# A change to a kernel

A Trainium2 kernel in raw Bass. Each change is traced through the code before it is run; then its result is given, and at the end why.

## The inputs

From the reference program:

~~~python
kernel_name = 'mk_xattn_ffn_d4_seqx_r8_e5bb70'
~~~

The reference program's inputs, by name, type and shape:

~~~text
x: float32 [8, 56, 128]
ctx_1024: float32 [8, 1500, 128]
mask_BxSxS2_bf0: bool [8, 56, 1500]
mask_SxS2_bk0: bool [56, 1500]
mask_BxS2_bk1: bool [8, 1500]
L0_xattn_Wq: float32 [128, 128]
L0_xattn_bq: float32 [128]
L0_xattn_Wk: float32 [128, 128]
L0_xattn_bk: float32 [128]
L0_xattn_Wv: float32 [128, 128]
L0_xattn_bv: float32 [128]
L0_xattn_Wo: float32 [128, 128]
L0_xattn_bo: float32 [128]
L0_ffn_ln1_w: float32 [128]
L0_ffn_ln1_b: float32 [128]
L0_ffn_ln2_w: float32 [128]
L0_ffn_ln2_b: float32 [128]
L0_ffn_w_qkv: float32 [128, 384]
L0_ffn_b_qkv: float32 [384]
L0_ffn_w_o: float32 [128, 128]
L0_ffn_b_o: float32 [128]
L0_ffn_w_gate: float32 [128, 8]
L0_ffn_w1: float32 [8, 128, 512]
L0_ffn_b1: float32 [8, 512]
L0_ffn_w2: float32 [8, 512, 128]
L0_ffn_b2: float32 [8, 128]
L1_xattn_W_Q: float32 [128, 128]
L1_xattn_W_K: float32 [128, 128]
L1_xattn_W_V: float32 [128, 128]
L1_xattn_W_O: float32 [128, 128]
L1_ffn_router_w: float32 [8, 128]
L1_ffn_w1: float32 [8, 512, 128]
L1_ffn_b1: float32 [8, 512]
L1_ffn_w2: float32 [8, 128, 512]
L1_ffn_b2: float32 [8, 128]
L2_xattn_Wq: float32 [128, 128]
L2_xattn_bq: float32 [128]
L2_xattn_Wk: float32 [128, 128]
L2_xattn_bk: float32 [128]
L2_xattn_Wv: float32 [128, 128]
L2_xattn_bv: float32 [128]
L2_xattn_Wo: float32 [128, 128]
L2_xattn_bo: float32 [128]
L2_ffn_sim_matrix: float32 [128, 16]
L2_ffn_gates: float32 [16]
L2_ffn_q_proj: float32 [16, 128, 64]
L2_ffn_k_proj: float32 [16, 128, 64]
L2_ffn_v_proj: float32 [16, 128, 64]
L2_ffn_o_proj: float32 [16, 64, 128]
L3_xattn_wq: float32 [16, 8, 8]
L3_xattn_bq: float32 [16, 8]
L3_xattn_wk: float32 [16, 8, 8]
L3_xattn_bk: float32 [16, 8]
L3_xattn_wv: float32 [16, 8, 8]
L3_xattn_bv: float32 [16, 8]
L3_xattn_wo: float32 [128, 128]
L3_xattn_bo: float32 [128]
L3_ffn_rw1: float32 [128, 128]
L3_ffn_rb1: float32 [128]
L3_ffn_rw2: float32 [128, 8]
L3_ffn_rb2: float32 [8]
L3_ffn_we1: float32 [8, 128, 512]
L3_ffn_be1: float32 [8, 512]
L3_ffn_we2: float32 [8, 512, 128]
L3_ffn_be2: float32 [8, 128]
~~~

## The kernel

This version passes the check below. Parts that the changes do not touch are left out, as marked.

~~~python
from contextlib import ExitStack
import concourse.bass as bass
from concourse import mybir
import numpy as np
F32 = mybir.dt.float32
F16 = mybir.dt.float16
BF16 = mybir.dt.bfloat16
U8 = mybir.dt.uint8
ALU = mybir.AluOpType
ACT = mybir.ActivationFunctionType
AX = mybir.AxisListType
P = 128
B, S, D = 8, 56, 128
H, DH = 16, 8
KV = 1500
KT = 12
KK = KV // KT
KPAD = 1504
L = 4
G = L * B
T = 2 * S
NT = B // 2
# ... lines 23 to 29 stand in the diff
SLOTS = 3
MASKED = (1, 2)
# ... lines 32 to 63 stand in the diff
    for g in range(G):
        if g % B == 0:
# ... lines 66 to 73 left out
def phase_steps(phase):
# ... lines 75 to 77 left out
    if kind == "affine":
        return {"dve": ["mul", "add"]}
    if kind == "turn":
        return {"pe": ["turned"], "act": ["copied"]}
# ... lines 82 to 91 stand in the diff
            pe += [f"h{e + 1}"] * (e + 1 < E) + [f"y{e}"]
        softmax = ["max", "shift", "sum", "recip", "probs"] * (n != 2)
# ... lines 94 to 106 left out
    return {"pe": ["sim2", "logits"] + [f"p{p}_{t}" for p in range(EP) for t in range(NT)] + ["qk_turned", "s", "t", "o"]
# ... lines 108 to 113 left out
            + ["masked", "smax", "sshift", "ssum", "srecip", "o"] + [f"mix{t}" for t in range(NT)] + ["added"]}
def program_order():
# ... lines 116 to 124 stand in the diff
            ln, turn = ln + 2, turn + 1
        seq.append(("turn", turn))
        turn += 1
# ... lines 128 to 142 left out
def build(nc, a, out):
# ... lines 144 to 146 left out
    with ExitStack() as ctx:
        def sb(name, shape, dt):
            return ctx.enter_context(nc.sbuf_tensor(name, shape, dt))
        def sem(name):
            return ctx.enter_context(nc.semaphore(name))
        ps = ctx.enter_context(nc.psum_tensor("ps", [P, 8, 512], F32))
        BANK_PV, BANK_AUX, N_AUX = 4, 5, 3
        ctxT = sb("ctxT", [P, 3, KV], F32)
        khi = sb("khi", [P, 2, KV], F16)
        klo = sb("klo", [P, 2, KV], F16)
        kq = sb("kq", [P, 2, QUADS, KPAD], F16)
        v_aug = sb("v_aug", [P, 2, KT, 8, 32], F32)
# ... lines 159 to 173 stand in the diff
        mask_t = sb("mask_t", [P, B, KT, S], BF16)
        keep = sb("keep", [P, TOK], F32)
        weights = sb("weights", [P, 5120], F32)
        big1 = sb("big1", [P, 4, TOK], F32)
        big2 = sb("big2", [P, 4, TOK], F32)
        big3 = weights[:, 3072:3072 + 4 * TOK].rearrange("p (a c) -> p a c", a=4)
        big0 = probs[:, :, :].rearrange("p a c -> p (a c)").rearrange("p (a c) -> p a c", a=4)
        kvw = sb("kvw", [P, L, 256], F32)
# ... lines 182 to 190 stand in the diff
        ones_b = sb("ones_b", [P, P], BF16)
        ones_f = sb("ones_f", [P, P], F32)
        bm16 = sb("bm16", [P, H], F16)
# ... lines 194 to 200 left out
        qnf = sb("qnf", [P, TOK], F32)
        qn16 = sb("qn16", [P, TOK], F16)
# ... lines 203 to 209 left out
        rw1 = sb("rw1", [P, D], F32)
        rb1 = sb("rb1", [P, 1], F32)
        b1 = sb("b1", [P, 3, E, FC], F32)
        b2 = sb("b2", [E, 3, D], F32)
        wg = sb("wg", [P, 3, E], F32)
        fw = sb("fw", [P, 4 * D], F32)
        fb = sb("fb", [P, 2], F32)
# ... lines 217 to 228 stand in the diff
        xw_in = sem("xw_in")
        weights_in = [sem(f"weights_in{i}") for i in range(SLOTS)]
        gated_in = sem("gated_in")
        mask_in = [sem(f"mask_in{i}") for i in range(2)]
        consts_ready = sem("consts_ready")
        pool_ready = sem("pool_ready")
        aux_filled = sem("aux_filled")
        khi_done = sem("khi_done")
        klo_done = sem("klo_done")
        v_done = sem("v_done")
        smax_done = sem("smax_done")
# ... lines 240 to 247 stand in the diff
        exp_done = sem("exp_done")
        pv_done = sem("pv_done")
# ... lines 250 to 255 stand in the diff
        pe_step, act_step, dve_step, pool_step = (steps[w] for w in ("pe", "act", "dve", "pool"))
        block = ctx.enter_context(nc.Block())
        def after(eng, who, phase, step):
# ... lines 259 to 264 stand in the diff
            per = [len([k for k in range(E) if k % SLOTS == s]) for s in range(SLOTS)]
            return 16 * (mi * per[e % SLOTS] + e // SLOTS + 1)
        def prior(ph, kind):
            seq = program_order()
            return [p for p in seq[:seq.index(ph)] if p[0] == kind][-1]
        def turn_sources():
# ... lines 271 to 277 stand in the diff
        mixed_t = ((o_all[:, 0, :], o_all[:, 1, :]), (yT[:, :], qnf[:, :]))
        s_buf = big0[0:T, 3, :]
# ... lines 280 to 286 stand in the diff
        @block.sync
        def _(sp):
# ... lines 289 to 313 stand in the diff
                    sp.wait_ge(scores_done, KT * (g - 1))
                else:
# ... lines 316 to 321 left out
            def load_mask(g):
                if masks_before(g) > 2:
# ... lines 324 to 336 stand in the diff
                    after(sp, "pe", former, f"f{NT - 1}" if l == 3 else "b2")
                if mi is None:
# ... lines 339 to 344 left out
                for g in range(l * B, (l + 1) * B):
                    if g + 3 < G:
                        sp.wait_ge(v_done, 3 * (g + 1))
                        sp.dma_start(ctxT[:, g % 3, :], a["ctxT"][(g + 3) % B]).then_inc(ctx_in[g % 3], 16)
# ... lines 349 to 362 left out
        def _(pool):
# ... lines 364 to 374 left out
            for ph in program_order():
# ... lines 376 to 378 left out
                elif kind == "gated":
                    after(pool, "dve", ph, "sim2_max")
                    nc.gpsimd.tensor_tensor(sim2[:, 2, :], sim2[:, 1, :], mhalf[:, 0:E2], ALU.pow).then_inc(pool_step, 1)
                    after(pool, "dve", ph, "y2_max")
                    nc.gpsimd.tensor_tensor(s1[:, 1, :], s1[:, 0, :], mhalf[0:T, 0:NT], ALU.pow).then_inc(pool_step, 1)
                elif kind == "self":
                    after(pool, "dve", ph, "k")
                    for t in range(NT):
                        if t:
                            after(pool, "pe", ph, f"s{t - 1}")
                        nc.gpsimd.tensor_tensor(big3.rearrange("p a c -> p (a c)").rearrange("p (h k) -> p h k", h=H),
                                                keep[:, t * T:(t + 1) * T].unsqueeze(1).broadcast_to([P, H, T]),
# ... lines 391 to 412 stand in the diff
        @block.tensor
        def _(pe):
            mm = nc.tensor.matmul
            def gated_pe(pe, ph):
                after(pe, "dve", ph, "sim2")
                after(pe, "act", prior(ph, "turn"), "copied")
                mm(ps[:, 1, 0:E2], ones_f[:, :], sim2[:, 0, :], start=True, stop=True).then_inc(pe_step, 1)
# ... lines 420 to 437 left out
                for t in range(NT):
                    cols = slice(t * T, (t + 1) * T)
# ... lines 440 to 450 left out
                def turn_mixed(t):
                    after(pe, "dve", ph, f"mix{t}")
                    for half in range(2):
                        if t >= 2:
                            after(pe, "act", ph, f"m{t - 2}{'ab'[half]}")
                        for c in range(4):
                            src = mixed[t % 2][:, (4 * half + c) * P:(4 * half + c + 1) * P]
# ... lines 458 to 468 left out
            def wait_evacuated(item):
                kind, g, i = item
                if kind == "K":
                    pe.wait_ge(khi_done, KS * g + i + 1)
                    pe.wait_ge(klo_done, KS * g + i + 1)
# ... lines 474 to 480 stand in the diff
                    pe.wait_ge(mrow_done, 2 * g + i + 1)
            def side(item):
                kind, g, i = item
                l, bk = g // B, bank(item)
                if place[item] >= N_AUX:
                    wait_evacuated(items[place[item] - N_AUX])
                if kind == "K":
                    if i == 0:
                        pe.wait_ge(ctx_in[g % 3], 16 * (g // 3 + 1))
                    last = mm(ps[:, bk, 0:KP], kvw[:, l, 0:D], ctxT[:, g % 3, i * KP:(i + 1) * KP], start=True, stop=True)
                elif kind == "V":
                    for j in range(4):
                        kt = 4 * i + j
                        last = mm(ps[0:KK, bk, j * D:(j + 1) * D], ctxT[:, g % 3, kt * KK:(kt + 1) * KK],
                                  kvw[:, l, D:2 * D], start=True, stop=True)
# ... lines 496 to 518 stand in the diff
                if kt == 0:
                    pe.wait_ge(kq_in[g % 2], 16 * 12 * (g // 2 + 1))
                    pe.wait_ge(qb_done, g + 1)
                    pe.wait_ge(mrow_done, 2 * (g + 1))
                if n >= 2:
                    pe.wait_ge(exp_done, n - 1)
                masked = g // B in MASKED
                for quad in range(QUADS):
                    dst = ps[:, 2 * (kt % 2) + quad // 2, (quad % 2) * 224:(quad % 2 + 1) * 224]
# ... lines 528 to 548 left out
            def attention(l):
                for g in range(l * B, (l + 1) * B):
# ... lines 551 to 554 left out
                    for kt, slot in enumerate(aux_slots(g)):
# ... lines 556 to 569 left out
                        values(g, kt, 1)
                side(("D", (l + 1) * B - 1, 0))
# ... lines 572 to 578 stand in the diff
            for ph in program_order():
                kind, n = ph
                if kind == "turn":
                    src, before = src_of_turn[n]
                    after(pe, "dve", before, "add" if before[0] == "affine" else "norm")
                    for t in range(NT):
# ... lines 585 to 592 stand in the diff
                    last.then_inc(pe_step, 1)
                elif kind == "q":
                    pe.wait_ge(xw_in, 16 * (n + 1))
                    after(pe, "act", prior(ph, "turn"), "copied")
                    mm(ps[:, 4, 0:TOK], xw[:, 0:D], yT[:, :], start=True, stop=True).then_inc(pe_step, 1)
                    for quad in range(QUADS):
                        last = mm(ps[:, quad, 0:TOK], xw[:, D * (1 + quad):D * (2 + quad)], yT[:, :], start=True, stop=True)
# ... lines 600 to 612 stand in the diff
                        mm(ps[:, 1, 0:TOK], rw1[:, :], yT[:, :], start=True, stop=True).then_inc(pe_step, 1)
                        after(pe, "act", ph, "r1")
# ... lines 615 to 650 left out
                    after(pe, "dve", ph, f"acc{E - 2}")
                    for t in range(NT):
# ... lines 653 to 658 stand in the diff
                    for t in range(NT):
                        last = mm(ps[0:T, 3, t * D:(t + 1) * D], yT[:, t * T:(t + 1) * T], fw[:, 2 * D:3 * D], start=True, stop=True)
# ... lines 661 to 701 left out
        def _(act):
            A = nc.scalar.activation
            def side(item):
                kind, g, i = item
                bk = bank(item)
# ... lines 707 to 709 left out
                if kind == "K":
                    if g >= 2 and i == 0:
                        act.wait_ge(kq_in[g % 2], 16 * 12 * (g // 2))
                    A(khi[:, g % 2, i * KP:(i + 1) * KP], ps[:, bk, 0:KP], ACT.Identity,
                      bias=xb[:, g // B, 0:1]).then_inc(khi_done, 1)
                elif kind == "V":
                    if g >= 2 and i == 0:
                        act.wait_ge(pv_done, KT * (g - 1))
# ... lines 718 to 728 stand in the diff
                        for item in head_items(g):
                            side(item)
                    for kt, slot in enumerate(aux_slots(g)):
# ... lines 732 to 735 left out
                        A(probs[0:KK, kt % 2, :].rearrange("p (a c) -> p a c", a=2),
                          ps[0:KK, 2 * (kt % 2):2 * (kt % 2) + 2, 0:448], ACT.Exp).then_inc(exp_done, 1)
# ... lines 738 to 743 left out
            for ph in program_order():
                kind, n = ph
                if kind == "turn":
# ... lines 747 to 755 stand in the diff
                    if n == 2:
                        act.wait_ge(const_in, 16 * N_CONST)
                        after(act, "pe", ph, "r1")
                        A(hbuf_T[:, :], ps[:, 1, 0:TOK], ACT.Silu, bias=rb1[:, 0:1]).then_inc(act_step, 1)
                        after(act, "dve", ph, "gap")
                        A(s1[:, 8, :], s1[:, 7, :], ACT.Exp).then_inc(act_step, 1)
                    else:
                        after(act, "dve", ph, "shift")
                        A(sm[:, 2, 0:32], sm[:, 1, 0:32], ACT.Exp).then_inc(act_step, 1)
                    act.wait_ge(const_in, 16 * N_CONST)
# ... lines 766 to 803 left out
        def _(dve):
            V = nc.vector
            TT, TS, STT = V.tensor_tensor, V.tensor_scalar, V.scalar_tensor_tensor
            def self_dve(dve, ph):
                V = nc.vector
                TT, TS, STT = V.tensor_tensor, V.tensor_scalar, V.scalar_tensor_tensor
# ... lines 810 to 843 left out
            def gated_dve(dve, ph, top2):
                V = nc.vector
                TT, TS, STT = V.tensor_tensor, V.tensor_scalar, V.scalar_tensor_tensor
# ... lines 847 to 932 left out
            def side(item):
                kind, g, i = item
                bk = bank(item)
                if kind == "K":
                    dve.wait_ge(khi_done, KS * g + i + 1)
                    if g >= 2 and i == 0:
                        dve.wait_ge(kq_in[g % 2], 16 * 12 * (g // 2))
                    STT(klo[:, g % 2, i * KP:(i + 1) * KP], ps[:, bk, 0:KP], xb[:, g // B, 0:1],
                        khi[:, g % 2, i * KP:(i + 1) * KP], ALU.add, ALU.subtract).then_inc(klo_done, 1)
                elif kind == "D":
# ... lines 943 to 972 stand in the diff
                if g:
                    dve.wait_ge(o_done, g)
                pv = ps[:, BANK_PV, 0:2 * T].rearrange("p (r h s) -> p r h s", r=2, h=2)
                TS(oc_t[:, :, :], pv[:, :, 0, :], cst[:, C_SEL:C_SEL + 1], None, ALU.mult).then_inc(oc_half, 1)
# ... lines 977 to 979 left out
            def attention(l):
                for g in range(l * B, (l + 1) * B):
# ... lines 982 to 984 left out
                    for kt, slot in enumerate(aux_slots(g)):
                        for _, item in slot:
# ... lines 987 to 992 stand in the diff
                def v(i):
                    return sm[:, i, 0:NT * n_e].rearrange("p (t e) -> p t e", e=n_e)
# ... lines 995 to 997 left out
                V.reduce_max(s1[:, 2, :], p, AX.X).then_inc(dve_step, 1)
# ... lines 999 to 1001 left out
                TT(v(5), v(3), rank, ALU.mult).then_inc(dve_step, 1)
# ... lines 1003 to 1019 left out
            def moe(ph, n):
# ... lines 1021 to 1044 left out
                else:
# ... lines 1046 to 1062 left out
                    TT(v(11), v(9), v(10), ALU.mult).then_inc(dve_step, 1)
                    did("cp")
                    TT(v(8), v(11), one(9), ALU.mult).then_inc(dve_step, 1)
                did("W")
                if n != 1:
                    TT(x[:, :, :], x[:, :, :], (hbuf if n == 0 else y)[:, :, :], ALU.add).then_inc(dve_step, 1)
                    did("base")
                for e in range(E):
                    after(dve, "pe", ph, f"y{e}")
                    for t in range(NT):
# ... lines 1073 to 1097 stand in the diff
                if kind == "ln":
                    src, dst = ln_io(n)
# ... lines 1100 to 1107 left out
                    TS(ve[:, :], mv[:, :, 1], 1e-5, None, ALU.add).then_inc(dve_step, 1)
# ... lines 1109 to 1113 left out
                elif kind == "affine":
                    w, b = (R_LN1W, R_LN1B) if n == 0 else (R_LN2W, R_LN2B)
                    TT(z[:, :, :], z[:, :, :], rows[:, w, :].unsqueeze(1).broadcast_to([T, NT, D]), ALU.mult).then_inc(dve_step, 1)
                    after(dve, "dve", ph, "mul")
                    TT(z[:, :, :], z[:, :, :], rows[:, b, :].unsqueeze(1).broadcast_to([T, NT, D]), ALU.add).then_inc(dve_step, 1)
                elif kind == "count":
# ... lines 1120 to 1154 stand in the diff
                elif kind == "moe":
                    moe(ph, n)
# ... lines 1157 to 1160 left out
def kernel(**inputs):
# ... lines 1162 to 1181 left out
    xw = np.zeros((L, P, 7 * D), f4)
    xb = np.zeros((P, L, 8), f4)
    rows = np.zeros((R_N, D), f4)
    for l, (wq, wk, wv, wo, bq, bk, bv, bo) in enumerate(layers):
# ... lines 1186 to 1188 left out
        for quad in range(QUADS):
# ... lines 1190 to 1198 left out
    rows[R_LN1W], rows[R_LN1B] = f["L0_ffn_ln1_w"], f["L0_ffn_ln1_b"]
    rows[R_LN2W], rows[R_LN2B] = f["L0_ffn_ln2_w"], f["L0_ffn_ln2_b"]
    rows[R_FBO], rows[R_FBV] = f["L0_ffn_b_o"], f["L0_ffn_b_qkv"][2 * D:]
# ... lines 1202 to 1204 left out
    cst = np.zeros((P, C_W), f4)
# ... lines 1206 to 1210 left out
    cst[:, C_SEL:C_SEL + 2] = p[:, None] % 16 // DH == np.arange(2)
    q, k = np.arange(T)[:, None], np.arange(T)[None, :]
# ... lines 1213 to 1219 stand in the diff
    mask = f["mask_BxSxS2_bf0"]
    tri = f["mask_SxS2_bk0"]
# ... lines 1222 to 1224 left out
        return np.concatenate([w1, w2], axis=2)
# ... lines 1226 to 1228 left out
    b1 = np.stack([f["L0_ffn_b1"], f["L1_ffn_b1"], f["L3_ffn_be1"]]).reshape(3, E, FC, P).transpose(3, 0, 1, 2)
    b2 = np.stack([f["L0_ffn_b2"], f["L1_ffn_b2"], f["L3_ffn_be2"]], axis=1)
    wg = np.stack([f["L0_ffn_w_gate"], f["L1_ffn_router_w"].T, f["L3_ffn_rw2"]], axis=1)
# ... lines 1232 to 1252 left out
~~~

## The check

Each version is built for the chip and then run in the instruction-level simulator with its race detector on. The run must end, and the outputs must be finite and agree with the reference within bounds. A version can fail by a data race, a semaphore race, a deadlock, NaN or inf, wrong values, a read of memory that it has not written, or a refusal by the build. The simulator fills memory that was never written with NaN and refuses most reads of bytes that still belong to an earlier tile.

## Change 1, to the kernel above

~~~diff
--- before.py
+++ after.py
@@ -23,7 +23,6 @@
 TOK = B * S
 QUADS, HQ = 4, 4
 HC = H * S
-CH = HC // P
 KS = 3
 KP = KV // KS
 E, F, FC = 8, 512, 4
@@ -32,32 +31,38 @@
 MASK = -32768.0
 NEG = -(2.0 ** 100)
 E2, HD2 = 16, 64
-C_ID, C_PERM, C_BM, C_M4, C_SEL, C_BLK, C_CAU, C_RANK, C_HOT = 0, 128, 256, 272, 276, 278, 390, 502, 518
-C_W = C_HOT + HC
+C_ID, C_PERM, C_BM, C_M4, C_SEL, C_BLK, C_CAU, C_RANK, C_W = 0, 128, 256, 272, 276, 278, 390, 502, 518
 R_LN1W, R_LN1B, R_LN2W, R_LN2B, R_BO, R_FBO, R_FBV, R_RB2, R_GATE = 0, 1, 2, 3, 4, 8, 9, 10, 11
 R_N = 12
 BEFORE, BETWEEN, HALFWAY = range(3)
+def chunk(g):
+    return 2 * S if g // B in MASKED else P
+def chunks(g):
+    return HC // chunk(g)
+def maxima_before(g):
+    return sum(KS * chunks(k) for k in range(g))
 def aux_slots(g):
     slots = [[] for _ in range(KT)]
     if (g + 1) % B:
-        n = 0
+        n, total = 0, KS * chunks(g + 1)
         for s in range(10):
-            for where in (BEFORE, HALFWAY) if s else (BEFORE, BETWEEN, HALFWAY):
+            for where in (BEFORE, HALFWAY) if s >= total - 20 else (BEFORE, BETWEEN, HALFWAY):
                 slots[s].append((where, ("S", g + 1, n)))
                 n += 1
-        slots[10] += [(BETWEEN, ("M", g + 1, 0)), (HALFWAY, ("M", g + 1, 1))]
+        assert n == total
+        slots[10] += [(BETWEEN, ("M", g + 1, 0)), (BETWEEN, ("M", g + 1, 1))]
     if g % B:
         slots[1].append((BETWEEN, ("D", g - 1, 0)))
-    slots[3].append((BETWEEN, ("V", g, 1)))
-    slots[6].append((BETWEEN, ("V", g, 2)))
+    slots[2].append((BETWEEN, ("V", g, 1)))
+    slots[5].append((BETWEEN, ("V", g, 2)))
     if g + 1 < G:
-        slots[11].append((HALFWAY, ("V", g + 1, 0)))
+        slots[11].append((BEFORE, ("V", g + 1, 0)))
     if g + 2 < G:
-        for i, s in enumerate((5, 8, 10)):
+        for i, s in enumerate((6, 8, 10)):
             slots[s].append((BETWEEN if s < 10 else BEFORE, ("K", g + 2, i)))
     return [sorted(slot, key=lambda entry: entry[0]) for slot in slots]
 def head_items(g):
-    return [("S", g, n) for n in range(CH * KS)] + [("M", g, 0), ("M", g, 1)]
+    return [("S", g, n) for n in range(chunks(g) * KS)] + [("M", g, 0), ("M", g, 1)]
 FIRST_ITEMS = [("K", 0, i) for i in range(KS)] + [("V", 0, 0)] + [("K", 1, i) for i in range(KS)]
 def all_items():
     items = list(FIRST_ITEMS)
@@ -82,10 +87,11 @@
     if kind == "count":
         return {"pe": ["count"], "dve": ["keep"]}
     if kind == "q":
-        return {"pe": ["qn", "q"], "act": ["hi", "hi_lo"],
-                "dve": ["qnf"] * (n == 2) + ["q16", "scaled"] + ["kept"] * (n == 2) + ["lo"]}
+        return {"pe": ["qn", "q"], "act": ["scaled", "hi0", "hi_lo0", "hi1", "hi_lo1"],
+                "pool": ["kept0"] * (n == 2) + ["lo0"] + ["kept1"] * (n == 2) + ["lo1"],
+                "dve": ["sbias"] + ["qnf"] * (n == 2) + ["q16", "with_bo"]}
     if kind == "out":
-        return {"dve": ["biased", "with_bo", "added"], "pe": ["projected"]}
+        return {"dve": ["added"], "pe": ["projected"]}
     if kind == "moe":
         pe = ["r1"] * (n == 2) + ["gate", "h0"]
         for e in range(E):
@@ -116,9 +122,7 @@
     seq = []
     turn = ln = moe = 0
     for l in range(L):
-        if l in MASKED:
-            seq.append(("count", l))
-        seq += [("ln", ln), ("turn", turn), ("q", l), ("out", l), ("ln", ln + 1)]
+        seq += [("ln", ln)] + [("count", l)] * (l in MASKED) + [("turn", turn), ("q", l), ("out", l), ("ln", ln + 1)]
         ln, turn = ln + 2, turn + 1
         if l == 0:
             seq += [("ln", ln), ("affine", 0), ("turn", turn), ("self", 0), ("ln", ln + 1), ("affine", 1)]
@@ -159,15 +163,16 @@
         probs = sb("probs", [P, 2, HC], F32)
         qn = sb("qn", [P, 2, H, S], F16)
         qb = sb("qb", [P, 2, QUADS, HQ, S], F16)
-        mx_part = sb("mx_part", [P, 2, CH, KS], F32)
-        mx = sb("mx", [P, 2, 8], F32)
+        mx_part = sb("mx_part", [P, 2, 8, KS], F32)
+        mx = sb("mx", [P, 2, 8], F16)
+        masked_scores = sb("masked_scores", [T, 2, KP], F32)
         oc_t = sb("oc_t", [P, 2, S], F32)
         oc = sb("oc", [P, 2, S], F32)
         rden = sb("rden", [P, 2, S], F32)
         o_all = sb("o_all", [P, 2, TOK], F32)
-        mask_u8 = sb("mask_u8", [S, 2, KV], U8)
-        tri_u8 = sb("tri_u8", [S, KV], U8)
-        mask_q = sb("mask_q", [P, 2, KV], BF16)
+        mask_u8 = sb("mask_u8", [T, 2, KV], U8)
+        tri_u8 = sb("tri_u8", [T, KV], U8)
+        mask_q = sb("mask_q", [T, 2, KV], BF16)
         maskT_u8 = sb("maskT_u8", [P, B, KT, S], U8)
         triT_u8 = sb("triT_u8", [P, KT, S], U8)
         padT_u8 = sb("padT_u8", [P, B, KT], U8)
@@ -182,9 +187,8 @@
         xw = sb("xw", [P, 7 * D], F32)
         xb = sb("xb", [P, L, 8], F32)
         rows = sb("rows", [T, R_N, D], F32)
-        cst = sb("cst", [P, C_W - HC], F32)
-        hot_f = big1[:, 0:2, :].rearrange("p a c -> p (a c)")
-        hot = sb("hot", [P, HC], BF16)
+        cst = sb("cst", [P, C_W], F32)
+        id16 = sb("id16", [P, P], F16)
         id_mask = sb("id_mask", [P, P], BF16)
         id_b = sb("id_b", [P, P], BF16)
         blk_b = sb("blk_b", [P, T], BF16)
@@ -217,12 +221,14 @@
         sim = sb("sim", [P, E2], F32)
         sim2 = sb("sim2", [P, 4, E2], F32)
         sumh = sb("sumh", [T, 4, H], F32)
+        sbias = sb("sbias", [P, 4], F32)
         ident = cst[:, C_ID:C_ID + P]
         perm = cst[:, C_PERM:C_PERM + P]
         qs = big1
         qv = big2[:, 0:2, :].rearrange("p a c -> p (a c)").bitcast(F16).rearrange("p (a c) -> p a c", a=4)
         qv_hi = big2[:, 2:4, :].rearrange("p a c -> p (a c)").bitcast(F16).rearrange("p (a c) -> p a c", a=4)
         ctx_in = [sem(f"ctx_in{i}") for i in range(3)]
+        cst_in = sem("cst_in")
         const_in = sem("const_in")
         kvw_in = sem("kvw_in")
         x_in = sem("x_in")
@@ -240,8 +246,10 @@
         mx_done = sem("mx_done")
         mrow_done = sem("mrow_done")
         kq_in = [sem(f"kq_in{i}") for i in range(2)]
+        first_qn_done = sem("first_qn_done")
         qn_done = sem("qn_done")
         qb_done = sem("qb_done")
+        maskq_half = sem("maskq_half")
         maskq_done = sem("maskq_done")
         maskt_done = sem("maskt_done")
         scores_done = sem("scores_done")
@@ -250,6 +258,7 @@
         oc_half = sem("oc_half")
         oc_done = sem("oc_done")
         rden_done = sem("rden_done")
+        o_half = sem("o_half")
         o_done = sem("o_done")
         out_done = sem("out_done")
         steps = {w: sem(f"{w}_step") for w in ("pe", "act", "dve", "pool")}
@@ -259,6 +268,8 @@
             eng.wait_ge(steps[who], at[(who, phase, step)])
         def bank(item):
             return BANK_AUX + place[item] % N_AUX
+        def q_scale(l):
+            return float(D) ** -0.5 if l == 2 else float(DH) ** -0.5
         def masks_before(g):
             return sum(1 for k in range(g + 1) if k // B in MASKED)
         def weights_count(mi, e):
@@ -271,7 +282,7 @@
             seq, out_ = program_order(), []
             for i, p in enumerate(seq):
                 if p[0] == "turn":
-                    q = seq[i - 1]
+                    q = [r for r in seq[:i] if r[0] != "count"][-1]
                     out_.append(("z" if q[0] == "affine" else "y", q))
             return out_
         mixed = (big0[0:T, :, :].rearrange("p a c -> p (a c)")[:, 0:E2 * HD2], weights[0:T, 4096:5120])
@@ -280,7 +291,7 @@
         hbuf_T = keep
         qkv = big1[0:T, :, :].rearrange("p a c -> p (a c)")[:, 0:768].rearrange("p (t c) -> p t c", t=NT)
         N_FILLS = 7
-        N_CONST = 15
+        N_CONST = 14
         def ln_io(n):
             lns = [(x, y), (x, y), (y, z), (hbuf, z)] + [(x, y)] * 6
             return lns[n]
@@ -289,25 +300,19 @@
             sp.dma_start(kvw[:, :, :], a["kvw"]).then_inc(kvw_in, 16)
             sp.dma_start(ctxT[:, 0, :], a["ctxT"][0]).then_inc(ctx_in[0], 16)
             sp.dma_start(xb[:, :, :], a["xb"]).then_inc(kvw_in, 16)
-            sp.dma_start(cst[:, :], a["cst"][:, 0:C_W - HC]).then_inc(const_in, 16)
+            sp.dma_start(cst[:, :], a["cst"]).then_inc(cst_in, 16)
             sp.dma_start(x[:, :, :], a["x"].rearrange("(t p) d -> p t d", p=T)).then_inc(x_in, 16)
             sp.dma_start(ctxT[:, 1, :], a["ctxT"][1]).then_inc(ctx_in[1], 16)
-            sp.dma_start(hot_f, a["cst"][:, C_W - HC:C_W]).then_inc(const_in, 16)
-            sp.dma_start(ctxT[:, 2, :], a["ctxT"][2]).then_inc(ctx_in[2], 16)
-            sp.dma_start(rows[:, :, :], a["rows"].rearrange("r d -> (r d)").partition_broadcast(T)
-                         .rearrange("p (r d) -> p r d", d=D)).then_inc(const_in, 16)
-            sp.dma_start(rw1[:, :], a["rw1"]).then_inc(const_in, 16)
-            sp.dma_start(rb1[:, :], a["rb1"]).then_inc(const_in, 16)
-            sp.dma_start(b1[:, :, :, :], a["b1"]).then_inc(const_in, 16)
-            sp.dma_start(b2[:, :, :], a["b2"]).then_inc(const_in, 16)
-            sp.dma_start(wg[:, :, :], a["wg"]).then_inc(const_in, 16)
-            sp.dma_start(fw[:, :], a["fw"]).then_inc(const_in, 16)
-            sp.dma_start(fb[:, :], a["fb"]).then_inc(const_in, 16)
-            sp.dma_start(sim[:, :], a["sim"]).then_inc(const_in, 16)
-            sp.dma_start(tri_u8[:, :], a["tri"]).then_inc(const_in, 16)
-            sp.dma_start(maskT_u8[0:KK, :, :, :], a["maskT"]).then_inc(const_in, 16)
-            sp.dma_start(triT_u8[0:KK, :, :], a["triT"]).then_inc(const_in, 16)
-            sp.dma_start(padT_u8[0:KK, :, :], a["padT"]).then_inc(const_in, 16)
+            sp.dma_start(xw[:, :], a["xw"][0]).then_inc(xw_in, 16)
+            def load_constants():
+                sp.dma_start(rows[:, :, :], a["rows"].rearrange("r d -> (r d)").partition_broadcast(T)
+                             .rearrange("p (r d) -> p r d", d=D)).then_inc(const_in, 16)
+                sp.dma_start(ctxT[:, 2, :], a["ctxT"][2]).then_inc(ctx_in[2], 16)
+                for dst, src in ((rw1[:, :], "rw1"), (rb1[:, :], "rb1"), (b1[:, :, :, :], "b1"), (b2[:, :, :], "b2"),
+                                 (wg[:, :, :], "wg"), (fw[:, :], "fw"), (fb[:, :], "fb"), (sim[:, :], "sim"),
+                                 (tri_u8[0:S, :], "tri"), (tri_u8[S:T, :], "tri"), (maskT_u8[0:KK, :, :, :], "maskT"),
+                                 (triT_u8[0:KK, :, :], "triT"), (padT_u8[0:KK, :, :], "padT")):
+                    sp.dma_start(dst, a[src]).then_inc(const_in, 16)
             def spread_keys(g):
                 sp.wait_ge(klo_done, KS * (g + 1))
                 if g >= 2:
@@ -324,13 +329,15 @@
                     sp.wait_ge(maskq_done, masks_before(g) - 2)
                 b = g % B
                 src = a["mask"][:, b, :] if g // B == 1 else a["pad"][b, :].partition_broadcast(S)
-                sp.dma_start(mask_u8[:, g % 2, :], src).then_inc(mask_in[g % 2], 16)
+                for half in range(2):
+                    sp.dma_start(mask_u8[half * S:(half + 1) * S, g % 2, :], src).then_inc(mask_in[g % 2], 16)
             spread_keys(0)
+            load_constants()
             spread_keys(1)
             for l in range(L):
                 if l:
                     after(sp, "pe", ("out", l - 1), "projected")
-                sp.dma_start(xw[:, :], a["xw"][l]).then_inc(xw_in, 16)
+                    sp.dma_start(xw[:, :], a["xw"][l]).then_inc(xw_in, 16)
                 mi = {0: 0, 1: 1, 3: 2}.get(l)
                 if l:
                     former = ("gated", 0) if l == 3 else ("moe", l - 1)
@@ -391,22 +398,35 @@
                                                 cst[:, C_BM:C_BM + H].unsqueeze(2).broadcast_to([P, H, T]), ALU.mult)\
                             .then_inc(pool_step, 1)
                 elif kind == "q":
+                    def low_parts(part):
+                        cols = (slice(0, S), slice(S, TOK))[part]
+                        if n == 2:
+                            after(pool, "act", ph, "scaled")
+                            width = cols.stop - cols.start
+                            nc.gpsimd.tensor_tensor(qs[:, :, cols], qs[:, :, cols],
+                                                    keep[:, cols].unsqueeze(1).broadcast_to([P, QUADS, width]), ALU.mult)\
+                                .then_inc(pool_step, 1)
+                        after(pool, "act", ph, f"hi_lo{part}")
+                        nc.gpsimd.tensor_tensor(qv[64:96, :, cols], qs[64:96, :, cols], qv_hi[64:96, :, cols], ALU.subtract)\
+                            .then_inc(pool_step, 1)
+                        after(pool, "pool", ph, f"lo{part}")
                     for b in range(B):
                         g = n * B + b
                         if b == 0:
                             pool.wait_ge(consts_ready, 1)
                             after(pool, "dve", ph, "q16")
-                        if g >= 2:
-                            pool.wait_ge(smax_done, CH * KS * (g - 1))
-                        src = qn16[:, b * S:(b + 1) * S].unsqueeze(1).broadcast_to([P, H, S])
-                        nc.gpsimd.tensor_tensor(qn[:, g % 2, :, :], src,
-                                                bm16[:, :].unsqueeze(2).broadcast_to([P, H, S]), ALU.mult)\
-                            .then_inc(qn_done, 1)
+                        else:
+                            if g >= 2:
+                                pool.wait_ge(smax_done, maxima_before(g - 1))
+                            src = qn16[:, b * S:(b + 1) * S].unsqueeze(1).broadcast_to([P, H, S])
+                            nc.gpsimd.tensor_tensor(qn[:, g % 2, :, :], src,
+                                                    bm16[:, :].unsqueeze(2).broadcast_to([P, H, S]), ALU.mult)\
+                                .then_inc(qn_done, 1)
+                            pool.wait_ge(qn_done, n * (B - 1) + b)
+                        if b < 2:
+                            low_parts(b)
                         if g >= 2:
                             pool.wait_ge(scores_done, KT * (g - 1))
-                        if b == 0:
-                            after(pool, "dve", ph, "lo")
-                            after(pool, "act", ph, "hi")
                         src = qv[0:96, :, b * S:(b + 1) * S].unsqueeze(2).broadcast_to([96, QUADS, HQ, S])
                         sel = m4[0:96, :].unsqueeze(1).unsqueeze(3).broadcast_to([96, QUADS, HQ, S])
                         nc.gpsimd.tensor_tensor(qb[0:96, g % 2, :, :, :], src, sel, ALU.mult).then_inc(qb_done, 1)
@@ -474,7 +494,7 @@
                 elif kind == "V":
                     pe.wait_ge(v_done, 3 * g + i + 1)
                 elif kind == "S":
-                    pe.wait_ge(smax_done, CH * KS * g + i + 1)
+                    pe.wait_ge(smax_done, maxima_before(g) + i + 1)
                 elif kind == "D":
                     pe.wait_ge(rden_done, g + 1)
                 else:
@@ -496,23 +516,22 @@
                 elif kind == "S":
                     c, k = divmod(i, KS)
                     if i == 0:
-                        pe.wait_ge(qn_done, g + 1)
-                        if l in MASKED:
-                            pe.wait_ge(maskq_done, masks_before(g))
-                    cols = slice(c * P, (c + 1) * P)
+                        if g % B == 0:
+                            pe.wait_ge(first_qn_done, l + 1)
+                        else:
+                            pe.wait_ge(qn_done, l * (B - 1) + g % B)
                     q2 = qn[:, g % 2, :, :].rearrange("p h s -> p (h s)")
-                    masked = l in MASKED
-                    last = mm(ps[:, bk, 0:KP], q2[:, cols], khi[:, g % 2, k * KP:(k + 1) * KP], start=True, stop=not masked)
-                    if masked:
-                        last = mm(ps[:, bk, 0:KP], hot[:, cols], mask_q[:, g % 2, k * KP:(k + 1) * KP], start=False, stop=True)
+                    last = mm(ps[0:chunk(g), bk, 0:KP], q2[:, c * chunk(g):(c + 1) * chunk(g)],
+                              khi[:, g % 2, k * KP:(k + 1) * KP], start=True, stop=True)
                 elif kind == "D":
                     pe.wait_ge(oc_done, g + 1)
                     last = mm(ps[:, bk, 0:2 * S], perm, oc[:, :, :].rearrange("p r s -> p (r s)"), start=True, stop=True)
                 else:
                     if i == 0:
                         pe.wait_ge(mx_done, g + 1)
-                    for j, c in enumerate(range(4 * i, min(4 * i + 4, CH))):
-                        last = mm(ps[0:1, bk, j * P:(j + 1) * P], mx[:, g % 2, c:c + 1], ident, start=True, stop=True)
+                    w = chunk(g)
+                    for j, c in enumerate(range(4 * i, min(4 * i + 4, chunks(g)))):
+                        last = mm(ps[0:1, bk, j * w:(j + 1) * w], mx[0:w, g % 2, c:c + 1], id16[0:w, 0:w], start=True, stop=True)
                 last.then_inc(aux_filled, 1)
             def scores(g, kt):
                 n = g * KT + kt
@@ -572,7 +591,7 @@
             pe.wait_ge(kvw_in, 32)
             for item in FIRST_ITEMS:
                 side(item)
-            pe.wait_ge(const_in, 16 * N_CONST)
+            pe.wait_ge(cst_in, 16)
             pe.wait_ge(consts_ready, 1)
             pe.wait_ge(pool_ready, N_FILLS)
             src_of_turn = turn_sources()
@@ -585,8 +604,7 @@
                         last = nc.tensor.transpose(ps[:, 0, t * T:(t + 1) * T], (y if src == "y" else z)[:, t, :], ident[0:T, 0:T])
                     last.then_inc(pe_step, 1)
                 elif kind == "count":
-                    pe.wait_ge(consts_ready, 1)
-                    pe.wait_ge(maskt_done, MASKED.index(n) + 1)
+                    pe.wait_ge(maskt_done, B * (MASKED.index(n) + 1))
                     after(pe, "dve", ("moe", n - 1), "b2")
                     for kt in range(KT):
                         last = mm(ps[:, 5, 0:TOK].rearrange("p (b s) -> p b s", s=S), ones_b[0:KK, :], mask_t[0:KK, :, kt, :], start=kt == 0, stop=kt == KT - 1)
@@ -600,13 +618,14 @@
                     last.then_inc(pe_step, 1)
                     attention(n)
                 elif kind == "out":
-                    after(pe, "dve", ph, "biased")
+                    pe.wait_ge(o_done, B * (n + 1))
                     for t in range(NT):
                         for r in range(2):
                             last = mm(ps[0:T, 3, t * D:(t + 1) * D], o_all[:, r, t * T:(t + 1) * T],
                                       xw[:, D * (5 + r):D * (6 + r)], start=r == 0, stop=r == 1)
                     last.then_inc(pe_step, 1)
                 elif kind == "moe":
+                    pe.wait_ge(const_in, 16 * N_CONST)
                     after(pe, "act", prior(ph, "turn"), "copied")
                     rT = yT
                     if n == 2:
@@ -653,6 +672,7 @@
                         last = mm(ps[0:T, 4, t * D:(t + 1) * D], keep[0:E, t * T:(t + 1) * T], b2[:, n, :], start=True, stop=True)
                     last.then_inc(pe_step, 1)
                 elif kind == "self":
+                    pe.wait_ge(const_in, 16 * N_CONST)
                     after(pe, "act", prior(ph, "turn"), "copied")
                     mm(ps[:, 4, 0:TOK], fw[:, 0:D], yT[:, :], start=True, stop=True)
                     mm(ps[:, 5, 0:TOK], fw[:, D:2 * D], yT[:, :], start=True, stop=True).then_inc(pe_step, 1)
@@ -718,11 +738,12 @@
                     dst = v_aug[0:KK, g % 2, 4 * i:4 * i + 4, :, 0:16].rearrange("p k t c -> p (k t) c")
                     A(dst, ps[0:KK, bk, :].rearrange("p (k c) -> p k c", c=16), ACT.Copy).then_inc(v_done, 1)
                 else:
-                    n = 512 if i == 0 else HC - 512
+                    first = 4 * chunk(g) * i
+                    last = min(first + 4 * chunk(g), HC)
                     row = qb[96:97, g % 2, :, :, :].rearrange("p a h s -> p (a h s)")
                     if i == 0 and g >= 2:
                         act.wait_ge(scores_done, KT * (g - 1))
-                    A(row[:, i * 512:i * 512 + n], ps[0:1, bk, 0:n], ACT.Copy, scale=-1.0).then_inc(mrow_done, 1)
+                    A(row[:, first:last], ps[0:1, bk, 0:last - first], ACT.Copy, scale=-1.0).then_inc(mrow_done, 1)
             def attention(l):
                 for g in range(l * B, (l + 1) * B):
                     if g % B == 0:
@@ -747,9 +768,15 @@
                     after(act, "pe", ph, "turned")
                     A(yT[:, :], ps[:, 0, 0:TOK], ACT.Copy).then_inc(act_step, 1)
                 elif kind == "q":
-                    after(act, "dve", ph, "kept" if n == 2 else "scaled")
-                    A(qv[0:64, :, :], qs[0:64, :, :], ACT.Copy).then_inc(act_step, 1)
-                    A(qv_hi[64:96, :, :], qs[64:96, :, :], ACT.Copy).then_inc(act_step, 1)
+                    after(act, "pe", ph, "q")
+                    after(act, "dve", ph, "sbias")
+                    for quad in range(QUADS):
+                        last = A(qs[:, quad, :], ps[:, quad, 0:TOK], ACT.Identity, bias=sbias[:, quad:quad + 1], scale=q_scale(n))
+                    last.then_inc(act_step, 1)
+                    for part, cols in enumerate((slice(0, S), slice(S, TOK))):
+                        after(act, *(("pool", ph, f"kept{part}") if n == 2 else ("act", ph, "scaled")))
+                        A(qv[0:64, :, cols], qs[0:64, :, cols], ACT.Copy).then_inc(act_step, 1)
+                        A(qv_hi[64:96, :, cols], qs[64:96, :, cols], ACT.Copy).then_inc(act_step, 1)
                     attention(n)
                 elif kind == "moe":
                     func = (ACT.Gelu_apprx_tanh, ACT.Relu, ACT.Silu)[n]
@@ -943,30 +970,47 @@
                     dve.wait_ge(aux_filled, place[item] + 1)
                     V.reciprocal(rden[:, :, :].rearrange("p r s -> p (r s)"), ps[:, bk, 0:2 * S]).then_inc(rden_done, 1)
                     dve.wait_ge(rden_done, g + 1)
-                    TT(o_all[:, :, (g % B) * S:(g % B + 1) * S], oc[:, :, :], rden[:, :, :], ALU.mult).then_inc(o_done, 1)
+                    cols = slice((g % B) * S, (g % B + 1) * S)
+                    TT(o_all[:, :, cols], oc[:, :, :], rden[:, :, :], ALU.mult).then_inc(o_half, 1)
+                    dve.wait_ge(o_half, g + 1)
+                    if g // B == 1:
+                        TT(o_all[:, :, cols], o_all[:, :, cols], keep[:, cols].unsqueeze(1).broadcast_to([P, 2, S]), ALU.mult)\
+                            .then_inc(o_done, 1)
+                    else:
+                        TT(o_all[:, :, cols], o_all[:, :, cols], xb[:, g // B, 6:8].unsqueeze(2).broadcast_to([P, 2, S]), ALU.add)\
+                            .then_inc(o_done, 1)
                 elif kind == "S":
                     c, k = divmod(i, KS)
                     dve.wait_ge(aux_filled, place[item] + 1)
-                    V.reduce_max(mx_part[:, g % 2, c, k:k + 1], ps[:, bk, 0:KP], AX.X).then_inc(smax_done, 1)
-                    if i == CH * KS - 1:
-                        dve.wait_ge(smax_done, CH * KS * (g + 1))
-                        V.reduce_max(mx[:, g % 2, 0:CH], mx_part[:, g % 2, :, :], AX.X).then_inc(mx_done, 1)
+                    w, masked = chunk(g), g // B in MASKED
+                    if masked:
+                        if i == 0:
+                            dve.wait_ge(maskq_done, masks_before(g))
+                        if i >= 2:
+                            dve.wait_ge(smax_done, maxima_before(g) + i - 1)
+                        V.tensor_tensor_reduce(out=masked_scores[:, i % 2, :], in0=ps[0:w, bk, 0:KP],
+                                               in1=mask_q[:, g % 2, k * KP:(k + 1) * KP], scale=1.0, scalar=NEG, op0=ALU.add,
+                                               op1=ALU.max, accum_out=mx_part[0:w, g % 2, c, k:k + 1]).then_inc(smax_done, 1)
+                    else:
+                        V.reduce_max(mx_part[:, g % 2, c, k:k + 1], ps[:, bk, 0:KP], AX.X).then_inc(smax_done, 1)
+                    if i == chunks(g) * KS - 1:
+                        dve.wait_ge(smax_done, maxima_before(g + 1))
+                        V.reduce_max(mx[0:w, g % 2, 0:chunks(g)], mx_part[0:w, g % 2, 0:chunks(g), :], AX.X).then_inc(mx_done, 1)
             def mask_by_query(g):
-                dve.wait_ge(mask_in[g % 2], 16 * ((masks_before(g) + 1) // 2))
-                if g >= 2:
-                    dve.wait_ge(smax_done, CH * KS * (g - 1))
+                dve.wait_ge(mask_in[g % 2], 32 * ((masks_before(g) + 1) // 2))
                 if g // B == 1:
-                    V.tensor_copy(mask_q[0:S, g % 2, :], mask_u8[:, g % 2, :]).then_inc(maskq_done, 1)
+                    V.tensor_scalar(mask_q[:, g % 2, :], mask_u8[:, g % 2, :], MASK, None, ALU.mult).then_inc(maskq_done, 1)
                 else:
-                    STT(mask_q[0:S, g % 2, :], tri_u8[:, :], 0.5, mask_u8[:, g % 2, :], ALU.is_lt, ALU.is_ge)\
-                        .then_inc(maskq_done, 1)
-            def masks_by_key(l):
-                for b in range(B):
-                    if l == 1:
-                        last = V.tensor_copy(mask_t[0:KK, b, :, :], maskT_u8[0:KK, b, :, :])
-                    else:
-                        last = STT(mask_t[0:KK, b, :, :], triT_u8[0:KK, :, :], 0.5,
-                                   padT_u8[0:KK, b, :].unsqueeze(2).broadcast_to([KK, KT, S]), ALU.is_lt, ALU.is_ge)
+                    dve.wait_ge(const_in, 16 * N_CONST)
+                    STT(mask_q[:, g % 2, :], tri_u8[:, :], 0.5, mask_u8[:, g % 2, :], ALU.is_lt, ALU.is_ge).then_inc(maskq_half, 1)
+                    dve.wait_ge(maskq_half, masks_before(g) - B)
+                    TS(mask_q[:, g % 2, :], mask_q[:, g % 2, :], MASK, None, ALU.mult).then_inc(maskq_done, 1)
+            def mask_by_key(l, b):
+                if l == 1:
+                    last = V.tensor_copy(mask_t[0:KK, b, :, :], maskT_u8[0:KK, b, :, :])
+                else:
+                    last = STT(mask_t[0:KK, b, :, :], triT_u8[0:KK, :, :], 0.5,
+                               padT_u8[0:KK, b, :].unsqueeze(2).broadcast_to([KK, KT, S]), ALU.is_lt, ALU.is_ge)
                 last.then_inc(maskt_done, 1)
             def combine(g):
                 dve.wait_ge(pv_done, KT * (g + 1))
@@ -987,6 +1031,13 @@
                             side(item)
                         if kt == KT - 1 and g + 2 < G and (g + 2) // B in MASKED:
                             mask_by_query(g + 2)
+                        if kt == 3 and g % B == 1:
+                            dve.wait_ge(const_in, 16 * N_CONST)
+                            TT(x[:, :, :], x[:, :, :], rows[:, R_BO + l, :].unsqueeze(1).broadcast_to([T, NT, D]), ALU.add)\
+                                .then_inc(dve_step, 1)
+                        if kt == 5 and l == 0:
+                            dve.wait_ge(const_in, 16 * N_CONST)
+                            mask_by_key(1, g)
                     combine(g)
                 side(("D", (l + 1) * B - 1, 0))
             def top2(ph, p, n_e):
@@ -1073,25 +1124,24 @@
                         last = STT(x[:, t, :], ps[0:T, 4 + e % 2, t * D:(t + 1) * D], sm[:, 8, t * E + e:t * E + e + 1],
                                    x[:, t, :], ALU.mult, ALU.add)
                     last.then_inc(dve_step, 1)
+                    if n == 1:
+                        mask_by_key(2, e)
                     did(f"acc{e}")
                 after(dve, "pe", ph, "b2")
                 TT(x[:, :, :], ps[0:T, 4, :].rearrange("p (t d) -> p t d", d=D), x[:, :, :], ALU.add).then_inc(dve_step, 1)
                 did("b2")
-            V.memset(mask_q[:, :, :], 0.0)
             V.memset(mask_t[:, :, :, :], 0.0)
             V.memset(ones_b[:, :], 1.0)
             dve.wait_ge(kvw_in, 32)
             for item in FIRST_ITEMS:
                 side(item)
-            dve.wait_ge(const_in, 16 * N_CONST)
-            V.tensor_copy(hot[:, :], hot_f)
+            dve.wait_ge(cst_in, 16)
+            V.tensor_copy(id16[:, :], ident)
             TS(id_mask[:, :], ident, MASK, None, ALU.mult)
             V.tensor_copy(id_b[:, :], ident)
             V.tensor_copy(blk_b[0:T, :], cst[0:T, C_BLK:C_BLK + T])
             V.tensor_copy(bm16[:, :], cst[:, C_BM:C_BM + H])
             V.tensor_copy(m4[:, :], cst[:, C_M4:C_M4 + HQ]).then_inc(consts_ready, 1)
-            dve.wait_ge(consts_ready, 1)
-            masks_by_key(1)
             dve.wait_ge(x_in, 16)
             for ph in program_order():
                 kind, n = ph
@@ -1120,35 +1170,21 @@
                     after(dve, "pe", ph, "count")
                     TS(keep[:, :], ps[:, 5, 0:TOK], KV - 0.5, None, ALU.is_lt).then_inc(dve_step, 1)
                 elif kind == "q":
+                    TS(sbias[:, :], xb[:, n, 2:6], q_scale(n), None, ALU.mult).then_inc(dve_step, 1)
                     after(dve, "pe", ph, "qn")
-                    scale = float(D) ** -0.5 if n == 2 else float(DH) ** -0.5
+                    scale = q_scale(n)
                     if n == 2:
                         TS(qnf[:, :], ps[:, 4, 0:TOK], xb[:, n, 1:2], scale, ALU.add, ALU.mult).then_inc(dve_step, 1)
                         after(dve, "dve", ph, "qnf")
                         TT(qn16[:, :], qnf[:, :], keep[:, :], ALU.mult).then_inc(dve_step, 1)
                     else:
                         TS(qn16[:, :], ps[:, 4, 0:TOK], xb[:, n, 1:2], scale, ALU.add, ALU.mult).then_inc(dve_step, 1)
-                    after(dve, "pe", ph, "q")
-                    for quad in range(QUADS):
-                        last = TS(qs[:, quad, :], ps[:, quad, 0:TOK], xb[:, n, 2 + quad:3 + quad], scale, ALU.add, ALU.mult)
-                    last.then_inc(dve_step, 1)
-                    if n == 2:
-                        after(dve, "dve", ph, "scaled")
-                        TT(qs[:, :, :], qs[:, :, :], keep[:, :].unsqueeze(1).broadcast_to([P, 4, TOK]), ALU.mult).then_inc(dve_step, 1)
-                    after(dve, "act", ph, "hi_lo")
-                    TT(qv[64:96, :, :], qs[64:96, :, :], qv_hi[64:96, :, :], ALU.subtract).then_inc(dve_step, 1)
+                    after(dve, "dve", ph, "q16")
+                    dve.wait_ge(consts_ready, 1)
+                    TT(qn[:, 0, :, :], qn16[:, 0:S].unsqueeze(1).broadcast_to([P, H, S]),
+                       bm16[:, :].unsqueeze(2).broadcast_to([P, H, S]), ALU.mult).then_inc(first_qn_done, 1)
                     attention(n)
-                    if n == 1:
-                        masks_by_key(2)
                 elif kind == "out":
-                    dve.wait_ge(o_done, B * (n + 1))
-                    if n == 1:
-                        TT(o_all[:, :, :], o_all[:, :, :], keep[:, :].unsqueeze(1).broadcast_to([P, 2, TOK]), ALU.mult).then_inc(dve_step, 1)
-                    else:
-                        TS(o_all[:, 0, :], o_all[:, 0, :], xb[:, n, 6:7], None, ALU.add)
-                        TS(o_all[:, 1, :], o_all[:, 1, :], xb[:, n, 7:8], None, ALU.add).then_inc(dve_step, 1)
-                    TT(x[:, :, :], x[:, :, :], rows[:, R_BO + n, :].unsqueeze(1).broadcast_to([T, NT, D]), ALU.add).then_inc(dve_step, 1)
-                    after(dve, "dve", ph, "with_bo")
                     after(dve, "pe", ph, "projected")
                     TT(x[:, :, :], ps[0:T, 3, :].rearrange("p (t d) -> p t d", d=D), x[:, :, :], ALU.add).then_inc(dve_step, 1)
                     after(dve, "dve", ph, "added")
@@ -1213,7 +1249,6 @@
     cst[0:T, C_BLK:C_BLK + T] = np.where(q // S == k // S, 0.0, NEG)
     cst[0:T, C_CAU:C_CAU + T] = np.where((q // S == k // S) & (k <= q), 0.0, NEG)
     cst[:, C_RANK:C_RANK + E2] = E2 - np.arange(E2)
-    cst[:, C_HOT:] = np.where(p[:, None] == np.tile(np.arange(S), H), MASK, 0.0)
     def by_key(m):
         m = m.reshape(m.shape[:-1] + (KT, KK))
         return np.moveaxis(m, -1, 0)
~~~

### Trace

1. The diff, hunk by hunk.
 - `CH` and `C_HOT` go. `chunk`, `chunks` and `maxima_before` arrive. `aux_slots` and `head_items` change.
 - Step names and phase order change: `q`, `out`, and `count` now after `ln`.
 - Buffers: `mx` becomes F16; `masked_scores`, `id16`, `sbias` are new; `mask_u8`, `tri_u8`, `mask_q` get T partitions; `hot` goes.
 - Semaphores: `cst_in`, `first_qn_done`, `maskq_half`, `o_half`. `N_CONST` becomes 14.
 - Sync: load order; two mask DMAs per group.
 - Pool: `low_parts`, and qn for b ≥ 1 only.
 - PE: S, M and `count` waits, const waits.
 - ACT: scaling from PSUM, halves of `hi`, M rows.
 - DVE: D, S, masks by query and by key, early `with_bo`, first qn.
 - Host: the hot columns of cst go.

2. Chunks. HC = 16·56 = 896. An unmasked group has 7 chunks of 128 and 21 maxima; a masked one has 8 of 112 and 24. In `aux_slots`, total 21 gives `s >= 1` two items: 3 + 9·2 = 21. Total 24 gives s = 0..3 three and six slots of two: 12 + 12 = 24. The assertion holds. `mx_part` with 8 columns holds both.

3. Mask alignment. A masked chunk c covers columns 112c..112c+111, that is two heads, so partition p is query p % 56. Does the mask follow that? `mask_u8[half * S:(half + 1) * S, ...]` and the two `tri_u8` loads repeat the rows at 0..55 and 56..111. Both halves agree. These are DMA destinations, so partition 56 is not an engine start.

4. Does anything read `mask_q` unwritten now that its memset is gone? The only printed reader is DVE over all T rows, and `mask_by_query` writes all T rows. For layer 2 the in-place TS follows `wait_ge(maskq_half, masks_before(g) - B)`; g = 16 gives 9 − 8 = 1, g = 23 gives 8. MASK = −2^15 is exact in bf16. Closed.

5. Mask DMA counts. Each group adds 32 to `mask_in[g % 2]`. g = 8 waits for 32·1, g = 9 for 32·1, g = 10 (masks_before 3) for 64. Two DMAs share a semaphore in flight, which the Trainium skill's DMA page warns about for partial counts; here the wait is for both in full. The next pair reuses the slot after `maskq_done` reaches masks_before − 2. Closed.

6. `masked_scores` double buffer. At i ≥ 2 the wait is `maxima_before(g) + i - 1`, exactly the count once item i−2 is done. At i = 0 and 1 of the next group, the former final reduction waited for `maxima_before(g + 1)`, so all former writes had finished. The operands are one PSUM input, one SBUF bf16 input, an SBUF output and a [112,1] accumulator. This respects the VectorE limit of one PSUM tensor input. NEG is only the fp32 seed of the max. The result is score + mask.

7. Does `mx` in F16 lose values? Masked maxima are near −32768, within fp16. ACT already rounded the negated row into F16 `qb`, so rounding moves earlier without an additional loss: `id16` contains 0 and 1 and one product is added. A fully masked row may be off by up to 16, which exp holds in fp32 and normalization cancels. A max reduction accumulates nothing; whether the builder objects to F16 output there, the Trainium skill does not say. This remains a small risk.

8. M rows. Masked: i = 0 fills 0:448, i = 1 fills 448:896. Unmasked: 0:512 and 512:896. PE writes `j * w` for four chunks, then the remaining 4 or 3. ACT's `first` and `last` match; 512 fp32 fit one bank. Both M items precede the next group's scores, which wait for `mrow_done` 2(g+1).

9. AUX order and deadlock. Slot 10 issues K2, M0, M1; slot 11 issues V(g+1,0). M0 waits for the second-last S, M1 for the last S, V for K2. S evacuation is DVE's alone; K2 needs ACT then DVE, both after an already issued matmul. V(g+1,0) on ACT waits for `pv_done` 12g, the previous group's values, long since issued by PE. V1 at slot 2 precedes kt 4 and V2 at slot 5 precedes kt 8. How ACT places items around exp stands in left-out lines. No printed wait closes a cycle.

10. Startup. spread_keys(0) needs K0; PE needs `kvw_in` 32 and ctx 0, all issued before. Context 2 is first needed in group 0's slot 6 and is issued after spread_keys(0). `const_in` total: rows 1, then 8 tensors, two tri, three masks: 14. `cst_in` guards ident, perm and every DVE constant conversion. Consumers of rw1, b1, fw, wg wait in `moe` and `self`; DVE waits at group 0, kt 5, before any affine. `xw` for layer 0 is loaded once and for l ≥ 1 after projected, so 16(n+1) holds.

11. qn. First groups are even: DVE writes slot 0 after own waits for q16 and `consts_ready`, and PE waits for l + 1. Others: 7l + b; Pool's seventh increment in layer 0 is b = 7, and layer 1's b = 1 is 8. For b = 1 in layer 1, g = 9, Pool waits for `maxima_before(8)`, all of layer 0. Group 10 waits for group 8's 24 maxima, produced by head items which, of the qn products, need only first qn. No cycle.

12. Query scaling. The old form is (ps + b)·scale; the new is ps·scale + `sbias` with sbias = b·scale, equal but for rounding. ACT steps run scaled, hi0, hi_lo0, hi1, hi_lo1, as declared; Pool kept0, lo0, kept1, lo1 likewise. For n = 2, hi0 waits for kept0, which waits for scaled and q16 (so keep is ready). qb for b = 0 reads columns 0:56 only, after its own lo0 wait, and hi_lo0 follows hi0 on strict-FIFO ACT. Can scores overwrite banks 0..3 while ACT reads them? Scores wait for `qb_done`, behind hi_lo0, behind scaled. Closed. Bank 4 is likewise behind q16.

13. The moved count. PE now waits `maskt_done` 8 and 16. Layer 0 kt 5 gives 8, moe 1 over e = 0..7 gives 8 more. In moe 1 the overwrite of `mask_t` follows PE y{e}, later in PE order than layer 1's scores. The first write after the memset has the `consts_ready` wait between. Keep is read from bank 5 before first qn, and PE's first S waits for that. `turn_sources` skips count, so turn still waits on the ln. `keep`'s old readers end with moe's PE b2, on which DVE waited.

14. The early bias. `with_bo` adds to x in the second group at kt 3 of each layer, matching the declared step after q16. Its explicit wait is gone. The final add waits for projected, PE waited for `o_done` B(n+1), and the last of those increments comes from a later DVE instruction on a strict FIFO. The read follows the write. x's earlier reader was the ln, finished before `y` was turned.

15. D. `o_half` orders the in-place second operation; layer 1 multiplies by keep, others add xb columns 6 and 7, as the removed whole-tensor code did. `combine` waits for `o_done` g, so oc stays intact. xb's reads follow `kvw_in`.

16. Space: −1792 B for hot, +4000 B masked_scores, +256 B id16, a few dozen more: about 2.5 KiB growth. Left-out allocations prevent a total.

17. No fault is established. The riskiest new access is the DVE write of `masked_scores` with its accumulator, closed by `dve.wait_ge(smax_done, maxima_before(g) + i - 1)`. Remaining doubt lies in the builder's view of F16 maxima, the space, and the left-out ACT slot code. The forecast is a pass.

Verdict before the run: it passes the check (chance of passing: 77 in 100).

### Result

The version passed the check.

## Why change 1 passed

A near version failed with a semaphore race:

~~~text
SemaphoreRace: Pool (I-703) increments semaphore 125:qn_done from 1 to 2 and is not ordered after PE (I-929)'s wait for it >= 1, which can be met by DVE (I-13277) (incremented it to 1) and also by this update: on hardware the wait may pass after either.
~~~

From that version to this one:

~~~diff
--- before.py
+++ after.py
@@ -166,5 +166,5 @@
         mx_part = sb("mx_part", [P, 2, 8, KS], F32)
         mx = sb("mx", [P, 2, 8], F16)
-        masked_scores = sb("masked_scores", [T, KP], F32)
+        masked_scores = sb("masked_scores", [T, 2, KP], F32)
         oc_t = sb("oc_t", [P, 2, S], F32)
         oc = sb("oc", [P, 2, S], F32)
@@ -247,4 +247,5 @@
         mrow_done = sem("mrow_done")
         kq_in = [sem(f"kq_in{i}") for i in range(2)]
+        first_qn_done = sem("first_qn_done")
         qn_done = sem("qn_done")
         qb_done = sem("qb_done")
@@ -422,4 +423,5 @@
                                                     bm16[:, :].unsqueeze(2).broadcast_to([P, H, S]), ALU.mult)\
                                 .then_inc(qn_done, 1)
+                            pool.wait_ge(qn_done, n * (B - 1) + b)
                         if b < 2:
                             low_parts(b)
@@ -515,5 +517,8 @@
                     c, k = divmod(i, KS)
                     if i == 0:
-                        pe.wait_ge(qn_done, g + 1)
+                        if g % B == 0:
+                            pe.wait_ge(first_qn_done, l + 1)
+                        else:
+                            pe.wait_ge(qn_done, l * (B - 1) + g % B)
                     q2 = qn[:, g % 2, :, :].rearrange("p h s -> p (h s)")
                     last = mm(ps[0:chunk(g), bk, 0:KP], q2[:, c * chunk(g):(c + 1) * chunk(g)],
@@ -982,5 +987,7 @@
                         if i == 0:
                             dve.wait_ge(maskq_done, masks_before(g))
-                        V.tensor_tensor_reduce(out=masked_scores[:, :], in0=ps[0:w, bk, 0:KP],
+                        if i >= 2:
+                            dve.wait_ge(smax_done, maxima_before(g) + i - 1)
+                        V.tensor_tensor_reduce(out=masked_scores[:, i % 2, :], in0=ps[0:w, bk, 0:KP],
                                                in1=mask_q[:, g % 2, k * KP:(k + 1) * KP], scale=1.0, scalar=NEG, op0=ALU.add,
                                                op1=ALU.max, accum_out=mx_part[0:w, g % 2, c, k:k + 1]).then_inc(smax_done, 1)
@@ -1176,5 +1183,5 @@
                     dve.wait_ge(consts_ready, 1)
                     TT(qn[:, 0, :, :], qn16[:, 0:S].unsqueeze(1).broadcast_to([P, H, S]),
-                       bm16[:, :].unsqueeze(2).broadcast_to([P, H, S]), ALU.mult).then_inc(qn_done, 1)
+                       bm16[:, :].unsqueeze(2).broadcast_to([P, H, S]), ALU.mult).then_inc(first_qn_done, 1)
                     attention(n)
                 elif kind == "out":
~~~

The easiest break is the split of the masked query `qn`. DVE now writes slot 0 for each layer's first group, and Pool writes the other seven. After `q16` Pool still runs `low_parts(0)` and the b = 0 product into `qb`, but none of its waits before the b = 1 product is on DVE's b = 0 product.

The near version counted both writers on `qn_done` and let PE pass on `pe.wait_ge(qn_done, g + 1)`. For g = 0 that is >= 1. The message shows DVE (I-13277) raising the semaphore to 1 and Pool (I-703) raising it to 2, with Pool's update not ordered after PE's wait (I-929). If Pool came first, PE could read slot 0 of `qn` before DVE had filled it.

The passing version gives each of the two `qn` semaphores one incrementing engine. DVE's product ends in `.then_inc(first_qn_done, 1)` and PE waits `first_qn_done, l + 1`. Pool's products alone raise `qn_done`, and PE waits `l * (B - 1) + g % B`: 1 for g = 1, 7 for g = 7, 8 for g = 9. The rule is that an increment which a wait does not count, but which could also meet it, must be ordered after that wait or after the increments that the wait counted.

The second `masked_scores` buffer, its `smax_done` wait and Pool's new `pool.wait_ge(qn_done, n * (B - 1) + b)` on its own product also differ between the versions. The message says nothing about them.

On a chip. No chip run of this version is shown, and a pass in the simulator leaves that open.

The trace in hindsight. The forecast was right. Step 11 decided it: its counts (7, 8, `maxima_before(8)`) recount correctly. It never says that `qn_done` has Pool as its only incrementer, so the real risk was closed by count alone. Step 17 ranks `masked_scores` riskiest, while the near run failed on `qn_done`.
Step 13 is loose in "Keep is read from bank 5": `TS(keep[:, :], ps[:, 5, 0:TOK], ...)` reads bank 5 and writes `keep`.
Step 16 is false in "a few dozen more": `sbias` +16, `mx_part` +24 and `mx` −32 net to 8 B, 2472 B in all.
The pass settles the doubts on F16 maxima, space and the left-out ACT slot code in steps 7, 9 and 16, for the build and simulator only.

To carry over. When a change moves one of several productions of a buffer to another engine, list the engines that increment its semaphore and ask whether the other engine's increment can meet the consumer's wait first; a correct total does not answer that.
